# A change to a kernel

A Trainium2 kernel in raw Bass. Each change is traced through the code before it is run; then its result is given, and at the end why.

## The inputs

The reference program's inputs, by name, type and shape:

~~~text
x: float32 [64, 128, 128]
ctx_1024: float32 [64, 120, 128]
mask_BxS2_bf1: bool [64, 120]
L0_attn_in_proj_w: float32 [4640, 128]
L0_attn_z_bias: float32 [256]
L0_attn_conv_w: float32 [4352, 4]
L0_attn_conv_b: float32 [4352]
L0_attn_D: float32 [32]
L0_attn_out_proj_w: float32 [128, 256]
L0_xattn_Wq: float32 [128, 128]
L0_xattn_bq: float32 [128]
L0_xattn_Wk: float32 [128, 128]
L0_xattn_bk: float32 [128]
L0_xattn_Wv: float32 [128, 128]
L0_xattn_bv: float32 [128]
L0_xattn_Wo: float32 [128, 128]
L0_xattn_bo: float32 [128]
L0_ffn_Wg: float32 [8, 128]
L0_ffn_W1: float32 [8, 256, 128]
L0_ffn_b1: float32 [8, 256]
L0_ffn_W2: float32 [8, 256, 128]
L0_ffn_b2: float32 [8, 256]
L0_ffn_W3: float32 [8, 128, 256]
L0_ffn_b3: float32 [8, 128]
L1_attn_Wq: float32 [128, 128]
L1_attn_Wk: float32 [128, 128]
L1_attn_Wv: float32 [128, 128]
L1_xattn_qkv_w: float32 [384, 128]
L1_xattn_qkv_b: float32 [384]
L1_xattn_sa_out_w: float32 [128, 128]
L1_xattn_sa_out_b: float32 [128]
L1_xattn_in_proj_w: float32 [384, 128]
L1_xattn_in_proj_b: float32 [384]
L1_xattn_mha_out_w: float32 [128, 128]
L1_xattn_mha_out_b: float32 [128]
L1_xattn_lin1_w: float32 [512, 128]
L1_xattn_lin1_b: float32 [512]
L1_xattn_lin2_w: float32 [128, 512]
L1_xattn_lin2_b: float32 [128]
L1_xattn_ln1_g: float32 [128]
L1_xattn_ln1_b: float32 [128]
L1_xattn_ln2_g: float32 [128]
L1_xattn_ln2_b: float32 [128]
L1_xattn_ln3_g: float32 [128]
L1_xattn_ln3_b: float32 [128]
L1_ffn_ew: float32 [6, 3]
L1_ffn_act_w: float32 [6]
L1_ffn_We: float32 [20, 128, 128]
L1_ffn_be: float32 [20, 128]
L1_ffn_Wq: float32 [6, 128, 128]
L1_ffn_Wk: float32 [6, 128, 128]
L1_ffn_Wv: float32 [6, 128, 128]
L1_ffn_Wo: float32 [6, 128, 128]
L1_ffn_ln_g: float32 [128]
L1_ffn_ln_b: float32 [128]
~~~

## The kernel

This version passes the check below. Parts that the changes do not touch are left out, as marked.

~~~python
from contextlib import ExitStack
import numpy as np
import concourse.bass as bass
from concourse import mybir
F32 = mybir.dt.float32
BF16 = mybir.dt.bfloat16
U8 = mybir.dt.uint8
U32 = mybir.dt.uint32
ALU = mybir.AluOpType
ACT = mybir.ActivationFunctionType
AX = mybir.AxisListType.X
P = 128
BATCH, TOK, CTX, DM = 64, 128, 120, 128
SLOTS = 4
TRIPS = BATCH // SLOTS
M_HEADS, M_STATE, M_INNER, TAPS = 32, 64, 256, 4
M_XBC = M_INNER + 2 * M_HEADS * M_STATE
M_BC_TILES = (M_XBC - M_INNER) // P
M_C0 = M_BC_TILES // 2
M_PD = M_INNER // M_HEADS
M_STEPS = M_HEADS // 8
CONV_JOBS = 1 + M_BC_TILES // 4
EXPERTS, DFF = 8, 256
FT = DFF // P
NODES, MAX_PREV, EDGES = 6, 5, 20
FF_TILES = 4
NEG_BIG = -1.0e30
WIDE0, WIDE1 = 128, 128
RING = 6
def cell_plan():
    plan, lind = [], 0
    for c in range(NODES):
        n = min(c + 1, MAX_PREV)
        src = c - n
        plan.append(dict(eq=lind + n - 1, ek=lind, ev=lind + n // 2, q=c, k=src + 1, v=src + n // 2 + 1))
        lind += n
    return plan
CELL = cell_plan()
class Attention:
    def __init__(self, n, heads, keys, causal=False, cell=None):
        self.n, self.heads, self.keys, self.causal, self.cell = n, heads, keys, causal, cell
        self.dh = DM // heads
        self.quads = heads // 4
        self.scale = float(1.0 / np.sqrt(np.float32(self.dh)))
CROSS0 = Attention(0, 16, CTX)
SELF1 = Attention(1, 16, TOK, causal=True)
CROSS1 = Attention(2, 8, CTX)
CELLS = [Attention(3 + c, 8, TOK, cell=c) for c in range(NODES)]
ATTENTIONS = [CROSS0, SELF1, CROSS1] + CELLS
MISC = {}
MISC_COLS = 0
# ... lines 52 to 56 left out
ROWS = {}
ROW_COLS = 0
# ... lines 59 to 64 left out
COLS = {}
COL_COLS = 0
# ... lines 67 to 70 left out
SHAPE = {}
SHAPE_COLS = 0
# ... lines 73 to 75 left out
def chain():
    def attention(a):
        if a.cell is not None:
            yield ("edges", a, 1)
        yield ("qkv", a, 1)
        yield ("scores", a, 1)
        yield ("turn_p", a, 1)
        yield ("pv", a, 1)
        if a is not SELF1:
            yield ("turn_o", a, 1)
            yield ("project", a, 1)
    def normed(name):
        yield ("norm", name, 1)
        yield ("turn_x", name, 1)
    yield ("dt", None, 1)
    yield ("z", None, 1)
    yield ("conv", 1, 9)
    yield ("conv", 2, 9)
    yield ("conv_silu", 1, 3)
    yield ("conv", 0, 3)
    yield ("cum", None, 6)
    yield ("conv_silu", 2, 4)
    yield ("conv", 3, 9)
    yield ("conv_silu", 0, 4)
    for c in range(4, CONV_JOBS):
        yield ("conv", c, 9)
        yield ("conv_silu", c - 1, 3)
    yield ("conv_silu", CONV_JOBS - 1, 2)
    yield ("turn_xs", None, 5)
    yield ("ssd", 0, 2)
    for t in range(1, M_STEPS):
        yield ("ssd", t, 9)
        yield ("ssd_out", t - 1, 3 if t > 1 else 2)
    yield ("ssd_out", M_STEPS - 1, 2)
    yield ("gated", None, 1)
    yield ("turn_y", None, 1)
    yield ("mixer_out", None, 1)
# ... lines 113 to 116 left out
    for c in range(EXPERTS * FT // 4):
        yield ("experts_up", c, 1)
    yield ("turn_comb", None, 1)
    yield ("experts_down", None, 1)
    yield from normed("x3")
    yield from attention(SELF1)
    yield from normed("x4")
    yield ("own_values", None, 1)
# ... lines 125 to 135 left out
    yield ("turn_node", None, 1)
    yield ("norm", "node", 1)
    yield ("add_x5", None, 1)
    yield ("norm", "x6", 1)
def engine_times(kind, what):
    residual = ("dve", 0.42, 1.06), ("pool", 1.22, 0.74)
    if kind == "scores":
        if what.quads == 4:
            return ("pool", 0, 3.4), ("pe", 3.6, 3.4), ("dve", 1.1, 4.7), ("act", 2.2, 3.4)
        return ("pool", 0, 1.8), ("pe", 2.05, 1.7), ("dve", 1.05, 2.4), ("act", 2.2, 1.1)
    if kind == "turn_p":
        if what.quads == 4:
            return ("pe", 0, 1.7), (("dve", 1.0, 5.3) if what.causal else ("act", 0.95, 1.9))
        return ("pe", 0, 0.87), ("act", 1.05, 0.96)
    if kind == "pv":
        return (("pe", 0, 0.4), ("dve", 0.6, 1.36), ("pool", 1.5, 0.74)) if what is SELF1 else (("pe", 0, 0.25), ("dve", 0.45, 0.45))
    if kind == "qkv":
        return ("pe", 0, 0.64), (("dve", 0.85, 0.71) if what in (CROSS0, CROSS1) else ("act", 0.85, 0.42))
    if kind == "edges":
        return ("pe", 0, 0.43 * len(what.sources) if hasattr(what, "sources") else 0.8), ("act", 0.85, 1.03)
    if kind == "project":
        return (("pe", 0, 0.43), ("dve", 0.62, 0.26)) if what.cell is not None else (("pe", 0, 0.22), *residual)
    if kind == "norm":
        return (("dve", 0, 0.26),) + ((("pool", 0.45, 0.94),) if what in ("xa", "xb", "xc", "node") else ())
    if kind == "conv":
        return ((("pe", 0, 0.43), ("act", 0.65, 0.69), ("dve", 0.9, 1.56)) if what == 0 else
                (("pe", 0, 0.87), ("act", 1.1, 1.38), ("dve", 1.6, 3.12)))
    if kind == "conv_silu":
        return ("act", 0, 0.52), ("pool", 0.7, 1.5 if what == 0 else 2.55)
    return {
        "dt": (("pe", 0, 1.0), ("act", 1.2, 1.75), ("dve", 2.0, 0.17)),
        "z": (("act", 0, 0.53), ("pool", 0.7, 1.48)),
        "cum": (("pe", 0, 0.25), ("dve", 0.45, 1.64)),
        "turn_xs": (("pe", 0, 0.22), ("act", 0.42, 0.26)),
        "ssd": (("pe", 0, 4.6), ("act", 1.06, 1.5), ("dve", 3.4, 1.2)),
        "ssd_out": (("pe", 0, 0.21),),
        "gated": (("dve", 0, 1.26),),
        "turn_y": (("pe", 0, 0.22), ("act", 0.42, 0.26)),
        "mixer_out": (("pe", 0, 0.6), ("dve", 0.8, 0.73), ("pool", 0.9, 1.26)),
        "turn_x": (("pe", 0, 0.11), ("act", 0.3, 0.16)),
        "turn_o": (("pe", 0, 0.11), ("act", 0.3, 0.16)),
        "gate": (("pe", 0, 0.05), ("dve", 0.42, 0.75)),
        "experts_up": (("pe", 0, 1.71), ("act", 1.07, 1.68), ("pool", 2.4, 2.55), ("dve", 2.75, 1.1)),
        "turn_comb": (("pe", 0, 0.11), ("act", 0.3, 0.16)),
        "experts_down": (("pe", 0, 3.7), ("dve", 2.04, 3.71), ("pool", 4.8, 0.74)),
        "own_values": (("pe", 0, 0.22), ("act", 0.42, 0.25)),
        "own_out": (("pe", 0, 0.22), *residual),
        "lin1": (("pe", 0, 0.87), ("act", 1.2, 1.0)),
        "lin2": (("pe", 0, 0.87), ("dve", 1.16, 1.06), ("pool", 1.22, 0.74)),
        "add_x4": (("dve", 0, 0.73), ("pool", 0.9, 0.74)),
        "turn_node": (("pe", 0, 0.11), ("dve", 0.36, 0.73), ("pool", 0.9, 0.74)),
        "add_x5": (("dve", 0, 0.73), ("pool", 0.9, 0.74)),
    }[kind]
def psum_jobs(kind, what, s):
    if kind == "conv":
        yield (kind, s, what)
    elif kind == "ssd":
        for name in ("decay", "bc"):
            for odd in range(2):
                yield (name, what, s, odd)
    elif kind in ("dt", "cum", "turn_xs", "turn_y", "mixer_out", "gate", "turn_comb", "own_values", "own_out", "lin1", "lin2",
                "turn_node"):
        yield (kind, s)
    elif kind == "turn_x":
        yield (kind, what, s)
    elif kind in ("edges", "qkv", "turn_o", "project"):
        yield (kind, what.n, s)
    elif kind in ("scores", "turn_p"):
        for j in range(what.quads):
            yield (kind, what.n, s, j)
    elif kind == "experts_up":
        yield ("up_g", s, what)
        yield ("up_v", s, what)
    elif kind == "experts_down":
        yield ("down_b", s)
        yield ("down", s, 0)
        yield ("down", s, 1)
HOP = 0.2
NEAR = 0.3
def schedule():
    items = list(chain())
    cost = [sum(t for _, _, t in engine_times(*i[:2])) for i in items]
    left = [sum(cost[k:]) for k in range(len(items) + 1)]
    free = dict(pe=0.0, act=0.0, dve=0.0, pool=0.0)
    ends = [[] for _ in range(SLOTS)]
    released = [0.0] * RING
    silus, blocks, sums, pvs = [0.0, 0.0], [0.0, 0.0], [0.0, 0.0], [0.0]
    unread = {}
    turns = 0
    def times(s):
        kind, what, lag = items[len(ends[s])]
        at = ends[s][-lag] + HOP if len(ends[s]) >= lag else 0.0
        out = []
        for engine, gap, t in engine_times(kind, what):
            at = max(at + gap, free[engine])
            if engine == "pe" and kind not in ("ssd_out", "pv"):
                at = max(at, released[-RING])
            if engine == "act" and kind in ("conv_silu", "experts_up"):
                at = max(at, silus[-2])
            if kind == "scores" and engine == "pool":
                at = max(at, blocks[-2])
            if kind == "ssd" and engine == "dve":
                at = max(at, sums[-2])
            if kind == "pv" and engine == "pe":
                at = max(at, pvs[-1])
            out.append((engine, at, at + t))
        return out
    while any(len(e) < len(items) for e in ends):
        late = [s for s in unread if len(released) - unread[s] >= RING - 1]
        choices = []
        for s in late or range(SLOTS):
            k = len(ends[s])
            if k < len(items) and (items[k][:2] != ("ssd", 0) or turns == s):
                choices.append((times(s)[0][1], -left[k], s))
        soonest = min(choices)[0]
        _, _, s = min((c for c in choices if c[0] <= soonest + NEAR), key=lambda c: c[1:])
        kind, what, _ = items[len(ends[s])]
        held = times(s)
        for engine, _, end in held:
            free[engine] = end
        end = max(t for _, _, t in held)
        if kind == "dt":
            unread[s] = len(released)
        if kind == "z":
            del unread[s]
        released += [end] * len(list(psum_jobs(kind, what, s)))
        if kind in ("conv_silu", "experts_up"):
            silus.append(held[-1 if kind == "conv_silu" else 2][2])
        if kind == "scores":
            blocks.append(held[1][2])
        if kind == "ssd_out":
            sums.append(end)
        if kind == "pv":
            pvs.append(held[1][2])
        ends[s].append(end)
        turns += kind == "gated"
        yield kind, what, s
SCHEDULE = list(schedule())
def order_of(*kinds):
    return {item: i for i, item in enumerate(x for x in SCHEDULE if x[0] in kinds)}
SCORES, PV, CONV, SSD = order_of("scores"), order_of("pv"), order_of("conv"), order_of("ssd")
SILU = order_of("conv_silu", "experts_up")
JOBS = [job for item in SCHEDULE for job in psum_jobs(*item)]
TURN = {job: (i % RING, i // RING + 1) for i, job in enumerate(JOBS)}
def build_decoder(nc, d, out):
    slots = range(SLOTS)
    ctx = ExitStack()
    with ctx:
        def sb(name, shape, dt=F32):
            return ctx.enter_context(nc.sbuf_tensor(name, shape, dt))
        def sem(name):
            return ctx.enter_context(nc.semaphore(name))
        in_w = sb("in_w", [P, M_XBC + M_INNER + M_HEADS])
        up_w = sb("up_w", [P, 2, EXPERTS * DFF])
        down_w = sb("down_w", [P, FT, EXPERTS, DM])
        edge_w = sb("edge_w", [P, EDGES, DM])
        cell_qk_w = sb("cell_qk_w", [P, 2, NODES, P])
        cell_vo_w = sb("cell_vo_w", [P, 2, NODES, DM])
# ... lines 294 to 335 left out
        def w(name):
            o, n = MISC[name]
            return misc_w[:, o:o + n]
        def row(name):
            o, n = ROWS[name]
            return rows[:, o:o + n]
        def col(name, i=0):
            o, n = COLS[name]
            return cols[:, o + i:o + i + 1]
        def colset(name):
            o, n = COLS[name]
            return cols[:, o:o + n]
        def const(name):
            o, n = SHAPE[name]
            return shape_c[:, o:o + n]
        ident = const("ident")
        ones_row = const("tri")[0:1, :]
        def tile(s, i, n=1):
            return big[:, s, i, :] if n == 1 else big[:, s, i:i + n, :]
        def x_T(s):
            return tile(s, 0)
        def attn_T(s, a):
            return tile(s, 1) if a.cell is None else tile(s, 15)
        def attn_N(s, a):
            return tile(s, 4) if a.cell is None else tile(s, 14)
        def edge_T(s, i):
            return tile(s, 7 + i)
        def queries_T(s):
            return tile(s, 11)
        def keys_T(s):
            return tile(s, 12)
        def probs(s, j):
            return tile(s, 16 + 4 * j, 4)
        def values(s, a):
            o = 0 if a.heads == 16 else 144
            return head_values[:, s, o:o + a.heads * (a.dh + 1)].rearrange("p (h c) -> p h c", h=a.heads)
# ... lines 372 to 380 left out
        bank = [ctx.enter_context(nc.psum_tensor(f"bank{i}", [P, 512], F32)) for i in range(RING)]
        acc = [ctx.enter_context(nc.psum_tensor(f"acc{i}", [P, 512], F32)) for i in range(2)]
# ... lines 383 to 419 left out
        WEIGHT_LOADS = 16 * 12
        block = ctx.enter_context(nc.Block())
        def arrived(eng, job):
            b, n = TURN[job]
            eng.wait_ge(bank_full[b], n)
            return bank[b]
        def read_out(ins, job):
            ins.then_inc(bank_read[TURN[job][0]], 1)
        def wait_read(eng, job):
            b, n = TURN[job]
            eng.wait_ge(bank_read[b], n)
        def end_trip(eng, name):
            eng.drain().then_inc(engines_done, 1)
            eng.wait_ge(go[name], 1)
            eng.nop().then_inc(go[name], -1)
        def conv_tiles(c):
            return range(2) if c == 0 else range(4 * c - 2, 4 * c + 2)
        def conv_result(s, c):
            if c == 0:
                return xs_N[:, s, :].rearrange("p (t c) -> p t c", t=2)
            return big[:, s, 4 * c - 4:4 * c, :]
        LN = {"x1": 0, "x2": 1, "x3": 2, "x4": 3, "xa": 4, "xb": 5, "xc": 6, "x5": 7, "node": 8, "x6": 9}
        AFFINE = {"xa": ("g1", "b1", 0), "xb": ("g2", "b2", 1), "xc": ("g3", "b3", 2), "node": ("gc", "bc", 3)}
        def exps_before(a):
            return sum(b.quads for b in ATTENTIONS[:a.n])
        @block.sync
        def _(sync):
            def load_x(i):
                sync.dma_start(x_in_T[:], d["x_T"][i]).then_inc(x_loaded, 16)
            def load_ctx(i):
                sync.dma_start(ctx_T[:], d["ctx_T"][i]).then_inc(ctx_loaded, 16)
                sync.dma_start(mask_u8[:], d["mask"][i].partition_broadcast(P)).then_inc(ctx_loaded, 16)
# ... lines 452 to 460 left out
            def store_and_clear(i):
                for s in slots:
                    sync.wait_ge(x_norm[s], LN["x6"] + 1)
                sync.dma_start(out[i], y[:]).then_inc(stored, 16)
                sync.wait_ge(stored, 16)
                sync.wait_ge(engines_done, 4)
                sync.sem_clear(trip_sems)
                sync.nop().then_inc(stored, -16)
                sync.nop().then_inc(res_loaded, -16)
# ... lines 470 to 487 left out
        def _(pe):
            order = iter(JOBS)
            def claim(job):
                assert next(order) == job, job
                b, n = TURN[job]
                if n > 1:
                    pe.wait_ge(bank_read[b], n - 1)
                for _ in range(17 if job == JOBS[0] else 0):
                    mm(bank[b][:], ident_h[:], causal_h[:, :].unsqueeze(1).to_broadcast([P, 4, P]))
                return bank[b]
            def filled(ins, job):
                ins.then_inc(bank_full[TURN[job][0]], 1)
            def mm(o, lhsT, rhs, start=True, stop=True):
                return pe.matmul(o, lhsT, rhs, start=start, stop=stop, skip_group_check=True)
            pe.wait_ge(weights_in, WEIGHT_LOADS)
            pe.wait_ge(dve_init, 1)
            pe.wait_ge(pool_init, 1)
            with pe.Fori(0, TRIPS):
                pe.wait_ge(x_loaded, 16)
                def projections(s):
                    b = claim(("dt", s))
                    mm(b[:, 0:M_INNER + M_HEADS], x_in_T[:, s, :], in_w[:, M_XBC:], stop=False)
                    filled(mm(b[:, 0:M_INNER], ones_row, row("z_bias")[0:1, :], start=False), ("dt", s))
                def conv_input(s, c):
                    job = ("conv", s, c)
                    b = claim(job)
                    for t, ch in enumerate(conv_tiles(c)):
                        ins = mm(b[:, t * P:(t + 1) * P], in_w[:, ch * P:(ch + 1) * P], x_in_T[:, s, :])
                    filled(ins, job)
                def running_sums(s):
                    b = claim(("cum", s))
                    pe.wait_ge(dt_ready[s], 1)
                    filled(mm(b[0:96, 0:TOK], dt3[:, s].rearrange("p a h -> p (a h)"), const("tri")), ("cum", s))
                def turn_xs(s):
                    b = claim(("turn_xs", s))
                    pe.wait_ge(silu_done, SILU[("conv_silu", 0, s)] + 1)
                    for c in range(2):
                        ins = pe.transpose(b[:, c * P:(c + 1) * P], xs_N[:, s, c * P:(c + 1) * P], ident)
                    filled(ins, ("turn_xs", s))
                def ssd_products(s, t):
                    if t == 0:
                        wait_read(pe, ("cum", s))
                    for odd in range(2):
# ... lines 531 to 533 left out
                        h0 = 8 * t + odd
                        heads = onehot_h[0:96, h0:h0 + 7:2]
                        mm(b[:], cum3[:, s, :], heads.unsqueeze(2).to_broadcast([96, 4, P]), start=False, stop=False)
                        for m in range(4):
                            h = h0 + 2 * m
# ... lines 539 to 542 left out
                    if t == 0:
                        pe.wait_ge(silu_done, SILU[("conv_silu", CONV_JOBS - 1, s)] + 1)
                    for m in range(4):
                        for odd in range(2):
# ... lines 547 to 549 left out
                            if m == 3:
                                filled(ins, ("bc", t, s, odd))
                def ssd_outputs(s, t):
                    u = SSD[("ssd", t, s)]
                    if t == 0:
                        wait_read(pe, ("turn_xs", s))
                        if s > 0:
                            pe.wait_ge(gated_ready[s - 1], 1)
                    for odd in range(2):
                        wait_read(pe, ("bc", t, s, odd))
                    for h in range(8 * t, 8 * t + 8):
                        heads = slice(h * M_PD, min(h * M_PD + WIDE0, M_INNER))
                        ins = mm(acc[0][:, heads], ring_l[:, 2 * (u % 2) + h % 2, h % 8 // 2 * P:(h % 8 // 2 + 1) * P],
                                 xs_N[:, s, heads])
                    ins.then_inc(ssd_read, 1)
                for kind, what, s in SCHEDULE:
                    if kind in ("edges", "qkv", "scores", "turn_p", "pv", "turn_o", "project"):
                        a, n = what, what.n
                    if kind == "dt":
                        projections(s)
                    elif kind == "conv":
                        conv_input(s, what)
                    elif kind == "cum":
                        running_sums(s)
                    elif kind == "turn_xs":
                        turn_xs(s)
                    elif kind == "ssd":
                        ssd_products(s, what)
                    elif kind == "ssd_out":
                        ssd_outputs(s, what)
                    elif kind == "turn_y":
# ... lines 581 to 592 left out
                    elif kind == "turn_x":
                        b = claim((kind, what, s))
                        if what in AFFINE:
                            pe.wait_ge(affine_done[s], AFFINE[what][2] + 1)
                        else:
                            pe.wait_ge(x_norm[s], LN[what] + 1)
                        src = {"x4": x_4[s], "xa": x_a[s]}.get(what, x_N[:, s, :])
                        filled(pe.transpose(b[:, 0:P], src, ident), (kind, what, s))
                    elif kind == "edges":
                        c = CELL[a.cell]
                        b = claim((kind, n, s))
                        if a.cell == 0:
                            wait_read(pe, ("turn_x", "x5", s))
                        else:
                            wait_read(pe, ("project", n - 1, s))
                        for i, (e, src) in enumerate(((c["eq"], c["q"]), (c["ek"], c["k"]), (c["ev"], c["v"]))):
                            ins = mm(b[:, i * P:(i + 1) * P], edge_w[:, e, :], tile(s, src))
                        filled(ins, (kind, n, s))
                    elif kind == "qkv":
                        b = claim((kind, n, s))
                        if a.cell is not None:
                            src_q, src_k, src_v = (edge_T(s, i) for i in range(3))
                            wait_read(pe, ("edges", n, s))
                            wq, wk, wv = cell_qk_w[:, 0, a.cell, :], cell_qk_w[:, 1, a.cell, :], cell_vo_w[:, 0, a.cell, :]
                        else:
                            src_q = x_T(s)
                            src_k = src_v = x_T(s) if a is SELF1 else ctx_T[:, s, :]
                            wait_read(pe, ("turn_x", {CROSS0: "x1", SELF1: "x3", CROSS1: "xa"}[a], s))
                            if a is CROSS0:
                                pe.wait_ge(ctx_loaded, 32)
                            wq, wk, wv = w(f"q{n}"), w(f"k{n}"), w(f"v{n}")
# ... lines 624 to 663 left out
                    elif kind == "turn_o":
                        b = claim((kind, n, s))
                        pe.wait_ge(o_ready, PV[("pv", a, s)] + 1)
                        filled(pe.transpose(b[:, 0:P], attn_N(s, a), ident), (kind, n, s))
                    elif kind == "project":
# ... lines 669 to 723 left out
                    elif kind == "turn_node":
                        b = claim((kind, s))
                        wait_read(pe, ("project", CELLS[-1].n, s))
                        filled(pe.transpose(b[:, 0:P], tile(s, NODES), ident), (kind, s))
                assert next(order, None) is None
                end_trip(pe, "pe")
        @block.scalar
        def _(act):
            with act.Fori(0, TRIPS):
                steps = [0]
                def link(ins):
                    steps[0] += 1
                    ins.then_inc(act_step, 1)
                    act.wait_ge(act_step, steps[0])
                def softplus(s):
                    b = arrived(act, ("dt", s))
                    link(act.activation(sp[:, s, 0, :], b[:, M_INNER:M_INNER + M_HEADS], ACT.Abs))
                    link(act.activation(sp[:, s, 0, :], sp[:, s, 0, :], ACT.Exp, scale=-1.0))
                    act.activation(sp[:, s, 1, :], sp[:, s, 0, :], ACT.Ln, bias=1.0).then_inc(softplus_ready[s], 1)
                def z_halves(s):
                    b = arrived(act, ("dt", s))
                    act.wait_ge(dt_ready[s], 1)
                    act.activation(z_silu[:, s, :], b[:, 0:M_INNER], ACT.Copy, scale=0.5)
                    read_out(act.activation(xs_N[:, s, :], b[:, 0:M_INNER], ACT.Tanh, scale=0.5), ("dt", s))
                def conv_heads(s, c):
                    b = arrived(act, ("conv", s, c))
                    if c == 0:
                        act.wait_ge(z_ready[s], 1)
                    v = conv_result(s, c)
                    for t, ch in enumerate(conv_tiles(c)):
                        ins = act.activation(v[:, t, :], b[:, t * P:(t + 1) * P], ACT.Identity,
                                             scale=col("taps", TAPS * ch + TAPS - 1), bias=col("conv_b", ch))
                    ins.then_inc(conv_head, 1)
                def conv_tanhs(s, c):
                    i = SILU[("conv_silu", c, s)]
                    v = conv_result(s, c)
                    n = v.shape[1]
                    wait_read(act, ("conv", s, c))
                    if i >= 2:
                        act.wait_ge(silu_done, i - 1)
                    act.activation(tanh_v[:, i % 2, 0:n * P].rearrange("p (t c) -> p t c", t=n), v,
                                   ACT.Tanh).then_inc(tanh_done, 1)
                for kind, what, s in SCHEDULE:
                    if kind == "dt":
                        softplus(s)
                    elif kind == "z":
                        z_halves(s)
                    elif kind == "conv":
                        conv_heads(s, what)
                    elif kind == "conv_silu":
                        conv_tanhs(s, what)
                    elif kind == "turn_xs":
                        b = arrived(act, (kind, s))
                        read_out(act.activation(xs_N[:, s, :], b[:, 0:M_INNER], ACT.Copy), (kind, s))
                    elif kind == "ssd":
                        u = SSD[(kind, what, s)]
                        for odd in range(2):
                            job = ("decay", what, s, odd)
                            b = arrived(act, job)
                            if u >= 2 and odd == 0:
                                act.wait_ge(ssd_read, u - 1)
                            read_out(act.activation(ring_l[:, 2 * (u % 2) + odd, :], b[:], ACT.Exp), job)
# ... lines 786 to 791 left out
                    elif kind == "edges":
# ... lines 793 to 798 left out
                        read_out(ins, (kind, what.n, s))
                    elif kind == "qkv" and (what is SELF1 or what.cell is not None):
                        job = (kind, what.n, s)
                        b = arrived(act, job)
                        act.activation(tile(s, 11, 2), b[:, 0:2 * P].rearrange("p (i t) -> p i t", i=2), ACT.Copy)
                        read_out(act.activation(values(s, what)[:, :, 0:what.dh],
                                                b[:, 2 * P:3 * P].rearrange("p (h c) -> p h c", h=what.heads),
                                                ACT.Copy), job)
                    elif kind == "scores":
                        for j in range(what.quads):
                            wait_read(act, (kind, what.n, s, j))
                            sc = probs(s, j)[:, :, 0:what.keys]
                            act.activation(sc, sc, ACT.Exp, scale=what.scale).then_inc(exp_done[s], 1)
                    elif kind == "turn_p" and not what.causal:
                        for j in range(what.quads):
                            job = (kind, what.n, s, j)
# ... lines 815 to 818 left out
                    elif kind == "turn_o":
                        b = arrived(act, (kind, what.n, s))
                        read_out(act.activation(attn_T(s, what), b[:, 0:P], ACT.Copy), (kind, what.n, s))
                    elif kind == "experts_up":
                        b = arrived(act, ("up_g", s, what))
                        i = SILU[(kind, what, s)]
                        u = hid[s][:, 4 * what:4 * what + 4, :]
                        for t in range(4):
# ... lines 827 to 850 left out
        def _(pool):
            pool.memset(minus_half[:], -0.5)
            pool.memset(head_values[:], 1.0).then_inc(pool_init, 1)
            pool.wait_ge(pool_init, 1)
            pool.wait_ge(weights_in, WEIGHT_LOADS)
            with pool.Fori(0, TRIPS):
                steps = [0]
                def link(ins):
                    steps[0] += 1
                    ins.then_inc(pool_step, 1)
                    pool.wait_ge(pool_step, steps[0])
                pool.wait_ge(ctx_loaded, 32)
                pool.tensor_scalar(key_off[:], mask_u8[0:3], -1.0, None, ALU.add).then_inc(mask_ready, 1)
                NORM_OF = {("mixer_out", None): "x1", ("project", CROSS0): "x2", ("experts_down", None): "x3",
                           ("pv", SELF1): "x4", ("own_out", None): "xa", ("project", CROSS1): "xb",
                           ("lin2", None): "xc", ("add_x4", None): "x5", ("turn_node", None): "node",
                           ("add_x5", None): "x6"}
                for kind, what, s in SCHEDULE:
                    name = NORM_OF.get((kind, what))
                    if name is not None:
                        pool.wait_ge(y_stats[s], LN[name] + 1)
                        link(pool.tensor_scalar(rstd[:, s, 0:1], mv[:, s, 1:2], 1e-6 if name == "node" else 1e-5, None,
                                                ALU.add))
                        pool.tensor_tensor(rstd[:, s, 1:2], rstd[:, s, 0:1], minus_half[:],
                                           ALU.pow).then_inc(rstd_ready[s], 1)
                    if kind == "mixer_out":
                        pool.tensor_copy(key_mask[s], mask_u8[:, s, :]).then_inc(mask_turned[s], 1)
                    if kind == "norm" and what in AFFINE:
                        g, b_, _ = AFFINE[what]
                        dst = x_a[s] if what in ("xa", "node") else x_N[:, s, :]
                        pool.wait_ge(x_norm[s], LN[what] + 1)
                        link(pool.tensor_tensor(dst, dst, row(g), ALU.mult))
                        pool.tensor_tensor(dst, dst, row(b_), ALU.add).then_inc(affine_done[s], 1)
                    elif kind == "scores":
                        a = what
                        o = SCORES[(kind, what, s)]
                        wait_read(pool, ("qkv", a.n, s))
                        if o >= 2:
                            a2, s2 = next(k[1:] for k, v in SCORES.items() if v == o - 2)
                            arrived(pool, (kind, a2.n, s2, a2.quads - 1))
                        shape = [P, a.heads, a.keys]
                        pool.tensor_tensor(key_blocks[:, o % 2, 0:a.heads, 0:a.keys],
                                           keys_T(s)[:, 0:a.keys].unsqueeze(1).to_broadcast(shape),
                                           const(f"heads{a.heads}").unsqueeze(2).to_broadcast(shape),
                                           ALU.mult).then_inc(blocks_ready, 1)
                    elif kind in ("conv_silu", "experts_up"):
                        i = SILU[(kind, what, s)]
                        u = conv_result(s, what) if kind == "conv_silu" else hid[s][:, 4 * what:4 * what + 4, :]
                        n = u.shape[1]
                        th = tanh_v[:, i % 2, 0:n * P].rearrange("p (t c) -> p t c", t=n)
# ... lines 901 to 909 left out
        def _(dve):
            inits = [0]
            def settle(ins):
                inits[0] += 1
                ins.then_inc(dve_init_step, 1)
                dve.wait_ge(dve_init_step, inits[0])
# ... lines 916 to 918 left out
            dve.tensor_scalar(neg_onehot_h[:], const("onehot"), -1.0, None, ALU.mult)
            for c, plan in enumerate(CELL):
                for i, e in enumerate((plan["eq"], plan["ek"], plan["ev"])):
                    o = ROWS["ew"][0] + 3 * c + i
                    dve.tensor_scalar(edge_bias[:, 3 * c + i:3 * c + i + 1], col("be", e), rows[:, o:o + 1], None,
# ... lines 924 to 929 left out
            with dve.Fori(0, TRIPS):
                steps = [0]
                def link(ins):
                    steps[0] += 1
                    ins.then_inc(dve_step, 1)
                    dve.wait_ge(dve_step, steps[0])
                def take(ins, job):
                    read_out(ins, job)
                    wait_read(dve, job)
                def y_statistics(s):
                    link(dve.bn_stats(stats[:, s, :], y[:, s, :]))
                    dve.bn_aggr(mv[:, s, :], stats[:, s, :]).then_inc(y_stats[s], 1)
                def normalise(name, s, dst):
                    dve.wait_ge(rstd_ready[s], LN[name] + 1)
                    dve.tensor_scalar(dst, y[:, s, :], mv[:, s, 0:1], rstd[:, s, 1:2], ALU.subtract,
                                      ALU.mult).then_inc(x_norm[s], 1)
                def add_residual(job, s, residual, bias=None):
                    b = arrived(dve, job)
                    take(dve.tensor_tensor(y[:, s, :], b[:, 0:DM], residual, ALU.add), job)
                    if bias is not None:
                        link(dve.tensor_tensor(y[:, s, :], y[:, s, :], row(bias), ALU.add))
                    y_statistics(s)
                def softplus_sum(s):
                    b = arrived(dve, ("dt", s))
                    dve.wait_ge(softplus_ready[s], 1)
                    a_log = b[:, M_INNER:M_INNER + M_HEADS].unsqueeze(1).to_broadcast([P, 3, M_HEADS])
                    ln = sp[:, s, 1, :].unsqueeze(1).to_broadcast([P, 3, M_HEADS])
                    dve.scalar_tensor_tensor(out=dt3[:, s], in0=a_log, scalar=0.0, in1=ln, op0=ALU.max,
                                             op1=ALU.add).then_inc(dt_ready[s], 1)
                def conv_taps(s, c):
                    dve.wait_ge(conv_head, CONV[("conv", c, s)] + 1)
                    b = bank[TURN[("conv", s, c)][0]]
                    v = conv_result(s, c)
                    tiles = conv_tiles(c)
                    first = steps[0]
                    for back in range(1, TAPS):
                        for t, ch in enumerate(tiles):
                            if back > 1:
                                dve.wait_ge(dve_step, first + (back - 2) * len(tiles) + t + 1)
                            ins = dve.scalar_tensor_tensor(out=v[:, t, back:], in0=b[:, t * P:(t + 1) * P - back],
                                                           scalar=col("taps", TAPS * ch + TAPS - 1 - back),
                                                           in1=v[:, t, back:], op0=ALU.mult, op1=ALU.add)
                            if back < TAPS - 1:
                                steps[0] += 1
                                ins.then_inc(dve_step, 1)
                            elif t == len(tiles) - 1:
                                read_out(ins, ("conv", s, c))
                def split_sums(s):
                    job = ("cum", s)
                    b = arrived(dve, job)
                    link(dve.tensor_copy(cum3[:, s, :], b[0:96, 0:TOK]))
                    link(dve.tensor_tensor(cum_rest[:], b[0:96, 0:TOK], cum3[:, s, :], ALU.subtract))
                    link(dve.tensor_copy(cum_mid[:], cum_rest[:]))
                    link(dve.tensor_copy(cum3[32:64, s, :], cum_rest[32:64, :]))
                    link(dve.tensor_tensor(cum_rest[:], cum_rest[:], cum_mid[:], ALU.subtract))
                    take(dve.tensor_copy(cum3[64:96, s, :], cum_rest[64:96, :]), job)
                def decay_products(s, t):
                    u = SSD[("ssd", t, s)]
                    for odd in range(2):
                        b = arrived(dve, ("bc", t, s, odd))
                        wait_read(dve, ("decay", t, s, odd))
                        m = ring_l[:, 2 * (u % 2) + odd, :]
                        read_out(dve.tensor_tensor(m, b[:], m, ALU.mult), ("bc", t, s, odd))
                def gate_output(s):
                    dve.wait_ge(ssd_read, M_STEPS * (s + 1))
                    dve.wait_ge(z_ready[s], 1)
                    xs = xs_N[:, s, :]
                    xs_h = xs.rearrange("p (h c) -> p h c", h=M_HEADS)
                    link(dve.tensor_tensor(xs_h, xs_h, row("D").unsqueeze(2).to_broadcast([P, M_HEADS, M_PD]),
                                           ALU.mult))
                    link(dve.tensor_tensor(xs, acc[0][:, 0:M_INNER], xs, ALU.add))
                    dve.tensor_tensor(xs, xs, z_silu[:, s, :], ALU.mult).then_inc(gated_ready[s], 1)
                for kind, what, s in SCHEDULE:
                    if kind in ("qkv", "scores", "turn_p", "pv", "project"):
                        a, n = what, what.n
                    if kind == "dt":
                        softplus_sum(s)
                    elif kind == "conv":
                        conv_taps(s, what)
                    elif kind == "cum":
                        split_sums(s)
                    elif kind == "ssd":
                        decay_products(s, what)
                    elif kind == "gated":
                        gate_output(s)
                    elif kind == "mixer_out":
                        dve.wait_ge(res_loaded, 16)
                        add_residual((kind, s), s, x_N[:, s, :])
                    elif kind == "norm":
                        dst = {"x4": x_4[s], "xa": x_a[s], "node": x_a[s], "x6": y[:, s, :]}.get(what, x_N[:, s, :])
                        normalise(what, s, dst)
                    elif kind == "qkv" and a in (CROSS0, CROSS1):
                        job = (kind, n, s)
                        b = arrived(dve, job)
                        dve.tensor_scalar(queries_T(s), b[:, 0:TOK], col(f"bq{n}"), None, ALU.add)
                        if a is CROSS0:
                            dve.wait_ge(mask_turned[s], 1)
                            dve.scalar_tensor_tensor(out=keys_T(s)[:, 0:CTX], in0=b[:, P:P + CTX], scalar=col("bk0"),
                                                     in1=key_mask[s], op0=ALU.add, op1=ALU.mult)
                        else:
                            dve.tensor_scalar(keys_T(s)[:, 0:CTX], b[:, P:P + CTX], col(f"bk{n}"), None, ALU.add)
                        bias = row(f"bv{n}")[0:CTX, :].rearrange("p (h c) -> p h c", h=a.heads)
                        read_out(dve.tensor_tensor(values(s, a)[0:CTX, :, 0:a.dh],
                                                   b[0:CTX, 2 * P:3 * P].rearrange("p (h c) -> p h c", h=a.heads),
                                                   bias, ALU.add), job)
                    elif kind == "scores":
                        first = steps[0]
                        banks = []
                        def less_maximum(j):
                            m = top_score[:, s, 4 * j:4 * j + 4]
                            dve.wait_ge(dve_step, first + j + 1)
                            read_out(dve.tensor_tensor(
                                probs(s, j)[:, :, 0:a.keys], banks[j],
                                m.unsqueeze(2).to_broadcast([P, 4, a.keys]), ALU.subtract), (kind, n, s, j))
                        for j in range(a.quads):
                            banks.append(arrived(dve, (kind, n, s, j))[:, 0:4 * a.keys].rearrange(
                                "p (m t) -> p m t", m=4))
                            steps[0] += 1
                            dve.tensor_reduce(top_score[:, s, 4 * j:4 * j + 4], banks[j], AX,
                                              ALU.max).then_inc(dve_step, 1)
                            if j:
                                less_maximum(j - 1)
                        less_maximum(a.quads - 1)
                    elif kind == "turn_p" and a.causal:
                        for j in range(a.quads):
                            dve.wait_ge(exp_done[s], exps_before(a) + j + 1)
                            link(dve.tensor_reduce(sums[:, s, 4 * j:4 * j + 4], probs(s, j), AX, ALU.add))
                            b = arrived(dve, (kind, n, s, j))
                            read_out(dve.tensor_tensor(probs(s, j), b[:].rearrange("p (m t) -> p m t", m=4),
                                                       const("tri").unsqueeze(1).to_broadcast([P, 4, TOK]),
                                                       ALU.mult), (kind, n, s, j))
                    elif kind == "pv":
                        o = PV[(kind, what, s)]
                        dve.wait_ge(pv_done, o + 1)
# ... lines 1064 to 1092 left out
                    elif kind == "experts_up":
                        job = ("up_v", s, what)
                        b = arrived(dve, job)
                        dve.wait_ge(silu_done, SILU[(kind, what, s)] + 1)
                        for t in range(4):
                            ht = hid[s][:, 4 * what + t, :]
# ... lines 1099 to 1148 left out
    def turned(v, n):
        return np.ascontiguousarray(v.reshape(n, P).T)
# ... lines 1151 to 1201 left out
def kernel(**inputs):
    import concourse.bacc as bacc
    from concourse.bass_utils import run_bass_kernel_spmd
    arrays = _host_layout({k: np.asarray(v) for k, v in inputs.items()})
    nc = bacc.Bacc("TRN2", target_bir_lowering=False, num_devices=1)
    d = {k: nc.dram_tensor("in_" + k, v.shape, mybir.dt.from_np(v.dtype), kind="ExternalInput").ap()
         for k, v in arrays.items()}
    out = nc.dram_tensor("out_x", (BATCH, TOK, DM), F32, kind="ExternalOutput").ap()
    build_decoder(nc, d, out.rearrange("(n s) t c -> n t s c", s=SLOTS))
    r = run_bass_kernel_spmd(nc, [{"in_" + k: v for k, v in arrays.items()}], core_ids=[0])
    return r.results[0]["out_x"]
~~~

## The check

Each version is built for the chip and then run in the instruction-level simulator with its race detector on. The run must end, and the outputs must be finite and agree with the reference within bounds. A version can fail by a data race, a semaphore race, a deadlock, NaN or inf, wrong values, a read of memory that it has not written, or a refusal by the build. The simulator fills memory that was never written with NaN and refuses most reads of bytes that still belong to an earlier tile. The race detector takes semaphore waits and drains, with what follows from them, as order. Queue order serves between TensorE's matmuls and transposes, except in the row-tile case below; on another engine it does not order a compute instruction's write after an earlier compute instruction's read, whatever the distance. It also counts as data races, when nothing orders them, two engines on one PSUM bank and 32-partition quadrant, reads included; two matmuls from different row tiles of one tiling mode into one bank and quadrant; and two Pool instructions in which different Q7 cores both read or both write the same 16 partitions, the cores being counted from each operand's start partition. A wait on an engine's compute instruction covers its earlier compute instructions. Most reads of SBUF or PSUM bytes last written under another tensor's name are refused, padding included.

## Change 1, to the kernel above

~~~diff
--- before.py
+++ after.py
@@ -1,3 +1,4 @@
+import bisect
 from contextlib import ExitStack
 import numpy as np
 import concourse.bass as bass
@@ -25,7 +26,7 @@
 NODES, MAX_PREV, EDGES = 6, 5, 20
 FF_TILES = 4
 NEG_BIG = -1.0e30
-WIDE0, WIDE1 = 128, 128
+WIDE0, WIDE1 = 64, 64
 RING = 6
 def cell_plan():
     plan, lind = [], 0
@@ -148,7 +149,8 @@
             return ("pe", 0, 1.7), (("dve", 1.0, 5.3) if what.causal else ("act", 0.95, 1.9))
         return ("pe", 0, 0.87), ("act", 1.05, 0.96)
     if kind == "pv":
-        return (("pe", 0, 0.4), ("dve", 0.6, 1.36), ("pool", 1.5, 0.74)) if what is SELF1 else (("pe", 0, 0.25), ("dve", 0.45, 0.45))
+        pe = ("pe", 0, 0.22 * what.heads)
+        return (pe, ("dve", pe[2] + 0.2, 1.36), ("pool", 1.5, 0.74)) if what is SELF1 else (pe, ("dve", pe[2] + 0.2, 0.45))
     if kind == "qkv":
         return ("pe", 0, 0.64), (("dve", 0.85, 0.71) if what in (CROSS0, CROSS1) else ("act", 0.85, 0.42))
     if kind == "edges":
@@ -167,8 +169,8 @@
         "z": (("act", 0, 0.53), ("pool", 0.7, 1.48)),
         "cum": (("pe", 0, 0.25), ("dve", 0.45, 1.64)),
         "turn_xs": (("pe", 0, 0.22), ("act", 0.42, 0.26)),
-        "ssd": (("pe", 0, 4.6), ("act", 1.06, 1.5), ("dve", 3.4, 1.2)),
-        "ssd_out": (("pe", 0, 0.21),),
+        "ssd": (("pe", 0, 3.2), ("act", 0.85, 1.5), ("dve", 2.3, 1.2)),
+        "ssd_out": (("pe", 0, 1.75),),
         "gated": (("dve", 0, 1.26),),
         "turn_y": (("pe", 0, 0.22), ("act", 0.42, 0.26)),
         "mixer_out": (("pe", 0, 0.6), ("dve", 0.8, 0.73), ("pool", 0.9, 1.26)),
@@ -212,55 +214,71 @@
         yield ("down", s, 1)
 HOP = 0.2
 NEAR = 0.3
+URGENCY = {}
 def schedule():
     items = list(chain())
     cost = [sum(t for _, _, t in engine_times(*i[:2])) for i in items]
     left = [sum(cost[k:]) for k in range(len(items) + 1)]
-    free = dict(pe=0.0, act=0.0, dve=0.0, pool=0.0)
+    busy = dict(pe=[], act=[], dve=[], pool=[])
     ends = [[] for _ in range(SLOTS)]
     released = [0.0] * RING
     silus, blocks, sums, pvs = [0.0, 0.0], [0.0, 0.0], [0.0, 0.0], [0.0]
-    unread = {}
+    last = {}
     turns = 0
+    def gap(engine, at, t):
+        spans = busy[engine]
+        if engine == "pe":
+            return max(at, spans[-1][1]) if spans else at
+        k = len(spans)
+        while k and spans[k - 1][1] > at:
+            k -= 1
+        for a, b in spans[k:]:
+            if at + t <= a:
+                break
+            at = max(at, b)
+        return at
     def times(s):
         kind, what, lag = items[len(ends[s])]
-        at = ends[s][-lag] + HOP if len(ends[s]) >= lag else 0.0
+        done = ends[s][:len(ends[s]) - lag + 1]
+        at = max(done) + HOP if done else 0.0
+        banks = len(list(psum_jobs(kind, what, s)))
         out = []
-        for engine, gap, t in engine_times(kind, what):
-            at = max(at + gap, free[engine])
-            if engine == "pe" and kind not in ("ssd_out", "pv"):
-                at = max(at, released[-RING])
-            if engine == "act" and kind in ("conv_silu", "experts_up"):
-                at = max(at, silus[-2])
+        nominal = 0.0
+        for engine, wait, t in engine_times(kind, what):
+            nominal += wait
+            at += wait
+            if engine == "pe":
+                for k in range(banks):
+                    at = max(at, released[len(released) - RING + k] - k * t / banks)
+            if kind in ("conv_silu", "experts_up") and engine in ("act", "pool"):
+                at = max(at, silus[-2] if engine == "act" else 0, last.get(("silu", engine), 0))
+            if kind == "conv" and engine == "act":
+                at = max(at, last.get(("conv", engine), 0))
             if kind == "scores" and engine == "pool":
-                at = max(at, blocks[-2])
-            if kind == "ssd" and engine == "dve":
+                at = max(at, blocks[-2], last.get(("scores", engine), 0))
+            if kind == "ssd" and engine == "act":
                 at = max(at, sums[-2])
             if kind == "pv" and engine == "pe":
                 at = max(at, pvs[-1])
-            out.append((engine, at, at + t))
+            at = gap(engine, at, t)
+            out.append((engine, at, at + t, at - nominal))
         return out
-    while any(len(e) < len(items) for e in ends):
-        late = [s for s in unread if len(released) - unread[s] >= RING - 1]
-        choices = []
-        for s in late or range(SLOTS):
-            k = len(ends[s])
-            if k < len(items) and (items[k][:2] != ("ssd", 0) or turns == s):
-                choices.append((times(s)[0][1], -left[k], s))
-        soonest = min(choices)[0]
-        _, _, s = min((c for c in choices if c[0] <= soonest + NEAR), key=lambda c: c[1:])
+    def place(s):
         kind, what, _ = items[len(ends[s])]
         held = times(s)
-        for engine, _, end in held:
-            free[engine] = end
-        end = max(t for _, _, t in held)
+        for engine, at, end, _ in held:
+            bisect.insort(busy[engine], (at, end))
+            for name, kinds in (("silu", ("conv_silu", "experts_up")), ("conv", ("conv",)), ("scores", ("scores",))):
+                if kind in kinds:
+                    last[name, engine] = end
+        end = max(t for _, _, t, _ in held)
         if kind == "dt":
             unread[s] = len(released)
         if kind == "z":
-            del unread[s]
-        released += [end] * len(list(psum_jobs(kind, what, s)))
+            released[unread.pop(s)] = end
+        released.extend([end] * len(list(psum_jobs(kind, what, s))))
         if kind in ("conv_silu", "experts_up"):
-            silus.append(held[-1 if kind == "conv_silu" else 2][2])
+            silus.append(next(t for e, _, t, _ in held if e == "pool"))
         if kind == "scores":
             blocks.append(held[1][2])
         if kind == "ssd_out":
@@ -268,14 +286,31 @@
         if kind == "pv":
             pvs.append(held[1][2])
         ends[s].append(end)
-        turns += kind == "gated"
-        yield kind, what, s
-SCHEDULE = list(schedule())
-def order_of(*kinds):
-    return {item: i for i, item in enumerate(x for x in SCHEDULE if x[0] in kinds)}
-SCORES, PV, CONV, SSD = order_of("scores"), order_of("pv"), order_of("conv"), order_of("ssd")
-SILU = order_of("conv_silu", "experts_up")
-JOBS = [job for item in SCHEDULE for job in psum_jobs(*item)]
+        return (kind, what, s), {e: t for e, t, *_ in held}
+    unread = {}
+    while True:
+        choices = []
+        for s in range(SLOTS):
+            while len(ends[s]) < len(items) and "pe" not in {e for e, *_ in engine_times(*items[len(ends[s])][:2])}:
+                yield place(s)
+                turns += items[len(ends[s]) - 1][0] == "gated"
+            k = len(ends[s])
+            if k < len(items) and (items[k][:2] != ("ssd", 0) or turns == s):
+                choices.append((max(t for *_, t in times(s)), -left[k] - URGENCY.get(items[k][0], 0), s))
+        if not choices:
+            if all(len(e) == len(items) for e in ends):
+                return
+            continue
+        soonest = min(choices)[0]
+        yield place(min((c for c in choices if c[0] <= soonest + NEAR), key=lambda c: c[1:])[2])
+PLAN = list(schedule())
+def engine_order(engine):
+    return [item for item, starts in sorted(PLAN, key=lambda p: p[1].get(engine, min(p[1].values())))]
+def order_of(kinds, engine="pe"):
+    return {item: i for i, item in enumerate(x for x in engine_order(engine) if x[0] in kinds)}
+SCORES, PV, CONV, SSD = (order_of((kind,)) for kind in ("scores", "pv", "conv", "ssd"))
+SILU = order_of(("conv_silu", "experts_up"), "act")
+JOBS = [job for item in engine_order("pe") for job in psum_jobs(*item)]
 TURN = {job: (i % RING, i // RING + 1) for i, job in enumerate(JOBS)}
 def build_decoder(nc, d, out):
     slots = range(SLOTS)
@@ -562,7 +597,7 @@
                         ins = mm(acc[0][:, heads], ring_l[:, 2 * (u % 2) + h % 2, h % 8 // 2 * P:(h % 8 // 2 + 1) * P],
                                  xs_N[:, s, heads])
                     ins.then_inc(ssd_read, 1)
-                for kind, what, s in SCHEDULE:
+                for kind, what, s in engine_order("pe"):
                     if kind in ("edges", "qkv", "scores", "turn_p", "pv", "turn_o", "project"):
                         a, n = what, what.n
                     if kind == "dt":
@@ -763,7 +798,7 @@
                         act.wait_ge(silu_done, i - 1)
                     act.activation(tanh_v[:, i % 2, 0:n * P].rearrange("p (t c) -> p t c", t=n), v,
                                    ACT.Tanh).then_inc(tanh_done, 1)
-                for kind, what, s in SCHEDULE:
+                for kind, what, s in engine_order("act"):
                     if kind == "dt":
                         softplus(s)
                     elif kind == "z":
@@ -865,7 +900,7 @@
                            ("pv", SELF1): "x4", ("own_out", None): "xa", ("project", CROSS1): "xb",
                            ("lin2", None): "xc", ("add_x4", None): "x5", ("turn_node", None): "node",
                            ("add_x5", None): "x6"}
-                for kind, what, s in SCHEDULE:
+                for kind, what, s in engine_order("pool"):
                     name = NORM_OF.get((kind, what))
                     if name is not None:
                         pool.wait_ge(y_stats[s], LN[name] + 1)
@@ -999,7 +1034,7 @@
                                            ALU.mult))
                     link(dve.tensor_tensor(xs, acc[0][:, 0:M_INNER], xs, ALU.add))
                     dve.tensor_tensor(xs, xs, z_silu[:, s, :], ALU.mult).then_inc(gated_ready[s], 1)
-                for kind, what, s in SCHEDULE:
+                for kind, what, s in engine_order("dve"):
                     if kind in ("qkv", "scores", "turn_p", "pv", "project"):
                         a, n = what, what.n
                     if kind == "dt":
~~~

### Trace

1. Hunks in order.
 a. `import bisect`: host code only.
 b. `WIDE0, WIDE1 = 64, 64`: column width of the matmuls into `acc[0]` (`ssd_outputs`) and, in lines left out, presumably `acc[1]`.
 c. `engine_times` for `pv`, `ssd`, `ssd_out`: planner numbers.
 d. `schedule()`: `free` becomes `busy` spans; `gap` may back-fill on act, dve and pool; `done` covers all items up to the lag; `place` returns a start per engine; items without a pe stage are placed at once.
 e. `PLAN`, `engine_order`, `order_of`: each engine gets its own order. `SCORES, PV, CONV, SSD` follow pe, `SILU` follows act, `JOBS`/`TURN` follow pe. Affected, among others: the six banks and counters `bank_full`, `bank_read`, `conv_head`, `silu_done`, `tanh_done`, `ssd_read`, `o_ready`.
 f. The four engine loops iterate over `engine_order(...)` rather than `SCHEDULE`.

2. Widths. `M_PD` = 256/32 = 8, so head h writes columns 8h to min(8h+64, 256). Head 0 writes 0..63, head 15 writes 120..183, head 31 writes 248..255. Each head needs only its own 8 columns, and a later head overwrites the surplus since `start` defaults to True. The Trainium skill says matmuls complete in program order, so the last writer of columns 8h..8h+7 is head h provided the heads run ascending, which `range(8 * t, 8 * t + 8)` gives. The width change is sound for `acc[0]`.

3. Does the planner itself run? `unread = {}` is bound in `schedule` before the first `place` call, so the closure finds it. `turns` is changed only in the generator body; `gated` has only a dve stage, so it is placed in the inner `while` and counted there. `gap` for pe returns at least the last pe end, so pe order is placement order; `claim`'s assertion on `JOBS` holds, since `JOBS` and the pe loop both follow `engine_order("pe")`. No build error is visible here.

4. Does each engine's code touch only kinds that have a start on that engine? The printed pool kinds (`NORM_OF`, affine `norm`, `scores`, `conv_silu`, `experts_up`) all carry a pool entry. Printed act and dve kinds likewise carry theirs. Only left-out branches remain unseen.

5. Counters shared across slots. `conv_head` is counted by act but indexed by pe order; `last.get(("conv", engine), 0)` keeps act convs in placement order, so they agree. `scores` on pool has the same guard. For `pv`, `pvs[-1]` holds the next pe start to the prior dve end, so `o_ready` keeps pe order. `silu` has guards on act and pool.

6. Same-slot order with lags above 1 is now the question, since one engine may swap two items of a slot. Item indices: dt 0, z 1, conv 1 at 2, conv 2 at 3, conv_silu 1 at 4, conv 0 at 5, cum 6, conv_silu 2 at 7, conv 3 at 8, conv_silu 0 at 9, conv 4 at 10, conv_silu 3 at 11. `done = ends[s][:len(ends[s]) - lag + 1]`.
 - conv_silu 2: len 7, lag 4, `ends[:4]`, which includes conv 2 (index 3).
 - conv_silu 0: len 9, lag 4, `ends[:6]`, which includes conv 0 (index 5).
 - conv_silu 3: len 11, lag 3, `ends[:9]`, which includes conv 3 (index 8).
 - conv_silu 8: index 20, lag 2, `ends[:19]`, which includes conv 8 (index 18).
 - conv_silu 1: `yield ("conv_silu", 1, 3)`, len 4, lag 3, `ends[:2]`, which is dt and z only. conv 1 at index 2 is not included.
 With one common order this was harmless, because the chain order put conv 1 first on every engine. Does the plan now put conv_silu 1 ahead of conv 1 on act?

7. Hand run of the planner.
 - dt slot 0: pe 0–1.0, act 1.2–2.95, dve 3.2–3.37. z slot 0 at once: act 3.57–4.10, pool 4.27–5.75.
 - Next choice: conv 1 slot 0 would end at 8.82 and dt slot 1 at 6.27, so dt slot 1 wins: act 4.10–5.85, dve 6.10–6.27; its z takes act 6.47–7.00.
 - dt slot 2 (end 9.17 against 10.57): act 7.00–8.75; z act 9.37–9.90.
 - dt slot 3 (end 12.07 against 13.47): act 9.90–11.65; z act 12.27–12.80.
 - conv 1 slot 0: pe 4.0–4.87; act wants 5.1 but needs 1.38, and the holes 5.85–6.47, 8.75–9.37 and 11.65–12.27 are 0.62 each. It lands at act 12.80–14.18, dve 14.40–17.52.
 - conv 1 of slots 1 to 3 follow, since they have more `left`: act from 14.18, 15.56, 16.94. Then conv 2 slot 0: act 18.32.
 - conv_silu 1 slot 0 is placed at once: `at` = 5.75 + 0.2 = 5.95, 0.52 long. `silus[-2]` and the `silu` guard are 0. The hole 5.85–6.47 takes 5.95–6.47 if the float comparison allows it; otherwise the hole 8.75–9.37 takes 8.75–9.27.
 Either way its act start lies before 12.80, where conv 1 of the same slot starts.

8. What act then does. `engine_order("act")` sorts by that start, so `conv_tanhs(0, 1)` is emitted before `conv_heads(0, 1)`. `conv_tanhs` runs `wait_read(act, ("conv", s, c))`. The job ("conv", 0, 1) is index 4 of `JOBS` after four dt jobs: bank 4, turn 1, so act waits for `bank_read[4]` ≥ 1. Bank 4's first job is this one, so only its reader can raise it: `read_out(ins, ("conv", s, c))` in dve's `conv_taps`. That begins with `dve.wait_ge(conv_head, CONV[("conv", c, s)] + 1)`, here 0 + 1. `conv_head` is raised by `ins.then_inc(conv_head, 1)` in act's `conv_heads`, and every such call is behind the stalled wait; the earliest is at 12.80. Act waits on dve and dve waits on act.

9. Can another path break the cycle? Pe's next job on bank 4 is a later turn and needs `bank_read[4]` itself. Pool's conv_silu needs `tanh_done` from act. Sync needs the trip to finish. Dve stops even sooner if act stalls ahead of dt slot 2's `softplus_ready`, which adds no increment. No printed line releases the wait. The unseen part of `conv_taps` is not needed, as the two deciding lines are printed.

10. On act, bank and race questions elsewhere are met only after this point. On act, the instructions before it (dt, z slot 0, dt slot 1) keep their old waits, and the two slots use different banks and tiles, so nothing there is a new race.

11. Weighing: the widths, counters and planner mechanics hold, but `conv_silu` 1 is planned without its conv dependency and is back-filled ahead of it on act. The stall comes in the first trip on every run. The forecast is a deadlock.

Verdict before the run: it deadlocks (chance of passing: 4 in 100).

### Result

The version deadlocked.

~~~text
DeadlockException: Deadlock detected!
simulate(): machine quiescent with 65 timeline(s) still parked — deadlock:
  core 0 I-183: parked on SemWait { wait: SyncWait { sync_type: semaphore, id: 122, ant_name: Some("bank_read1"), wait_mode: sem_ge_imm, wait_value: Some(1), wait_reg: None }, receive_overhead_ns: 29 }
  core 0 I-3270: parked on SemWait { wait: SyncWait { sync_type: semaphore, id: 123, ant_name: Some("bank_read2"), wait_mode: sem_ge_imm, wait_value: Some(1), wait_reg: None }, receive_overhead_ns: 8 }
  core 0 I-4484: parked on SemWait { wait: SyncWait { sync_type: semaphore, id: 122, ant_name: Some("bank_read1"), wait_mode: sem_ge_imm, wait_value: Some(1), wait_reg: None }, receive_overhead_ns: 35 }
[cut]
~~~

## Trying a fix

Steps 6 to 8 found it. `bank_read1` at 1 is ("dt", 1)'s release, made by act's z of slot 1, planned behind the stalled `conv_tanhs(0, 1)`. The message is cut before any `bank_read4` line. `conv_silu` 1 needs lag 2, so that `ends[:3]` holds conv 1.

~~~diff
--- before.py
+++ after.py
@@ -93,5 +93,5 @@
     yield ("conv", 1, 9)
     yield ("conv", 2, 9)
-    yield ("conv_silu", 1, 3)
+    yield ("conv_silu", 1, 2)
     yield ("conv", 0, 3)
     yield ("cum", None, 6)
~~~

With lag 2 the tanh of `conv_silu` 1 is planned after the end of conv 1, so act emits `conv_heads` first. The other printed `conv_silu`, `turn_xs`, `ssd` and `ssd_out` lags already include their producers. The shifted plan changes banks and orders throughout. Unprinted chain items and waits, or a race hidden behind the stall, remain the risk, which is moderate because the counters keep their guards. Chance of passing: 66 in 100.

The patched version passed the check.

The run confirms that lag 2 cures the fault; the patched version was not run on a chip. It gives up only back-filling this tanh ahead of its conv, and the per-engine orders stay. The try's "before any `bank_read4` line" takes over step 8's bank, which is false: `("conv", 0, 1)` is job 2, so the awaited counter is `bank_read2`, which the message shows. The try's sentence on the other lags is false for `ssd` 1 to 3: their lag of 9 takes in `ends[:15]`, `ends[:17]` and `ends[:19]`, so not, respectively, `conv_silu` 6, 7 and 8 at indices 17, 19 and 20, whose tiles they read. They are safe because pe keeps placement order, which puts them behind `ssd` 0, whose lag takes all three in.

## Why change 1 failed

A wait that stands in front of its own cause never ends. Here act's `conv_heads` has to raise `conv_head` before dve's `conv_taps` can release the bank that `conv_tanhs` waits for. The rule comes from the code; the Trainium skill's page on hangs names unsatisfiable semaphore waits, so a chip would hang too (not run). The old kernel had the same lag, but every engine followed the one `SCHEDULE`, with `conv` 1 first.

The trace in hindsight. The forecast was right. Step 6 decided it, by finding that `ends[:2]` omits `conv` 1; steps 7 and 8 carried it to the cycle, with a wrong bank.

Step 7 compares ends, but `max(t for *_, t in times(s))` takes the last field, `at - nominal`. Dt slot 1 still wins its choice, at 2.90 against 3.00: both lie within `NEAR`, and it has more `left`. In the next choice `conv` 1 slot 0, reckoned before slot 1's z is placed, has 4.75 against 5.80 for dt slot 2, and wins. It lands at pe 2.00, act 7.00–8.38 and dve 8.60–11.72, so the order and times that step 7 gives from dt slot 2 to `conv` 2 slot 0 are false; the 5.95 for `conv_silu` 1 holds.

Step 8's index 4, bank 4 and 12.80 are therefore false: the job is index 2 of `JOBS`, bank 2, turn 1, and `conv_heads(0, 1)` stands at 7.00. Step 9's bank 4 is likewise bank 2. Its remark that dve stops sooner, at dt slot 2, is false: dve meets the `conv_head` wait at 8.60, before dt slot 2 at 11.72. Its "unseen part of `conv_taps`" does not exist, since that function is printed whole.

Step 7 left open whether 5.95–6.47 or 8.75–9.27 was taken. It is the first, ahead of slot 1's z, as the wait for `bank_read1` at 1 in the message shows; in the true plan the hole 8.75–9.37 does not arise. Step 1b's remark on `acc[1]` rested on left-out lines.

To carry over. When one shared issue order becomes separately sorted, back-filled orders per engine, recount each planner lag against the item list to see that it, or an order that the planner still keeps, covers the real producer; an old lag may have been safe only because every engine kept chain order.
